# Tail of the MLP: loop order of the second layer's matmuls, the split of its ReLU between the Scalar and Vector engines, and the waits before the output layer

A Trainium2 kernel in raw Bass, reviewed for correctness before it was run.

## The reference

~~~python
import numpy as np
import jax
import jax.numpy as jnp
def _softmax(x, axis=-1):
    return jax.nn.softmax(x, axis=axis)
def _gelu(x):
    return jax.nn.gelu(x, approximate=True)
def _silu(x):
    return jax.nn.silu(x)
def _sigmoid(x):
    return jax.nn.sigmoid(x)
def _layernorm(x, axis=-1, eps=1e-05):
    m = jnp.mean(x, axis=axis, keepdims=True)
    v = jnp.var(x, axis=axis, keepdims=True)
    return (x - m) / jnp.sqrt(v + eps)
def _scatter_add(tgt, idx, src, axis=0):
    return tgt.at[idx].add(src)
def _segment_sum(src, seg, n):
    return jax.ops.segment_sum(src, seg, n)
kernel_name = 'mk_dlrm_tower_d1_rec_r8_d5c9ba'
def setup_inputs(seed: int=0):
    np.random.seed(seed)
    _w = jnp.asarray
    def _rec_inputs():
        import jax
        import jax.numpy as jnp
        _tk = jax.random.key(seed)
        dense_ctx = jax.random.normal(jax.random.fold_in(_tk, 190), (512, 16), jnp.float32)
        ids = jnp.stack([jax.random.randint(jax.random.fold_in(_tk, 200 + f), (512,), 0, v, jnp.int32) for f, v in enumerate([1250, 1250, 12500, 12500, 1250, 1000, 12500, 125000, 1250, 125000, 1000, 1000, 1000, 1000, 12500, 1000, 125000, 12500, 12500, 1000, 125000, 1250, 125000, 1000, 1250, 12500, 1000, 1250, 125000, 12500, 12500, 1250, 1000, 1250, 1250, 12500, 1000, 1250, 12500, 1000])], axis=1)
        tbl_0 = 0.05 * jax.random.normal(jax.random.fold_in(_tk, 500 + 0), (1250, 32), jnp.float32)
        tbl_1 = 0.05 * jax.random.normal(jax.random.fold_in(_tk, 500 + 1), (1250, 32), jnp.float32)
        tbl_2 = 0.05 * jax.random.normal(jax.random.fold_in(_tk, 500 + 2), (12500, 32), jnp.float32)
        tbl_3 = 0.05 * jax.random.normal(jax.random.fold_in(_tk, 500 + 3), (12500, 32), jnp.float32)
        tbl_4 = 0.05 * jax.random.normal(jax.random.fold_in(_tk, 500 + 4), (1250, 32), jnp.float32)
        tbl_5 = 0.05 * jax.random.normal(jax.random.fold_in(_tk, 500 + 5), (1000, 32), jnp.float32)
        tbl_6 = 0.05 * jax.random.normal(jax.random.fold_in(_tk, 500 + 6), (12500, 32), jnp.float32)
        tbl_7 = 0.05 * jax.random.normal(jax.random.fold_in(_tk, 500 + 7), (125000, 32), jnp.float32)
        tbl_8 = 0.05 * jax.random.normal(jax.random.fold_in(_tk, 500 + 8), (1250, 32), jnp.float32)
        tbl_9 = 0.05 * jax.random.normal(jax.random.fold_in(_tk, 500 + 9), (125000, 32), jnp.float32)
        tbl_10 = 0.05 * jax.random.normal(jax.random.fold_in(_tk, 500 + 10), (1000, 32), jnp.float32)
        tbl_11 = 0.05 * jax.random.normal(jax.random.fold_in(_tk, 500 + 11), (1000, 32), jnp.float32)
        tbl_12 = 0.05 * jax.random.normal(jax.random.fold_in(_tk, 500 + 12), (1000, 32), jnp.float32)
        tbl_13 = 0.05 * jax.random.normal(jax.random.fold_in(_tk, 500 + 13), (1000, 32), jnp.float32)
        tbl_14 = 0.05 * jax.random.normal(jax.random.fold_in(_tk, 500 + 14), (12500, 32), jnp.float32)
        tbl_15 = 0.05 * jax.random.normal(jax.random.fold_in(_tk, 500 + 15), (1000, 32), jnp.float32)
        tbl_16 = 0.05 * jax.random.normal(jax.random.fold_in(_tk, 500 + 16), (125000, 32), jnp.float32)
        tbl_17 = 0.05 * jax.random.normal(jax.random.fold_in(_tk, 500 + 17), (12500, 32), jnp.float32)
        tbl_18 = 0.05 * jax.random.normal(jax.random.fold_in(_tk, 500 + 18), (12500, 32), jnp.float32)
        tbl_19 = 0.05 * jax.random.normal(jax.random.fold_in(_tk, 500 + 19), (1000, 32), jnp.float32)
        tbl_20 = 0.05 * jax.random.normal(jax.random.fold_in(_tk, 500 + 20), (125000, 32), jnp.float32)
        tbl_21 = 0.05 * jax.random.normal(jax.random.fold_in(_tk, 500 + 21), (1250, 32), jnp.float32)
        tbl_22 = 0.05 * jax.random.normal(jax.random.fold_in(_tk, 500 + 22), (125000, 32), jnp.float32)
        tbl_23 = 0.05 * jax.random.normal(jax.random.fold_in(_tk, 500 + 23), (1000, 32), jnp.float32)
        tbl_24 = 0.05 * jax.random.normal(jax.random.fold_in(_tk, 500 + 24), (1250, 32), jnp.float32)
        tbl_25 = 0.05 * jax.random.normal(jax.random.fold_in(_tk, 500 + 25), (12500, 32), jnp.float32)
        tbl_26 = 0.05 * jax.random.normal(jax.random.fold_in(_tk, 500 + 26), (1000, 32), jnp.float32)
        tbl_27 = 0.05 * jax.random.normal(jax.random.fold_in(_tk, 500 + 27), (1250, 32), jnp.float32)
        tbl_28 = 0.05 * jax.random.normal(jax.random.fold_in(_tk, 500 + 28), (125000, 32), jnp.float32)
        tbl_29 = 0.05 * jax.random.normal(jax.random.fold_in(_tk, 500 + 29), (12500, 32), jnp.float32)
        tbl_30 = 0.05 * jax.random.normal(jax.random.fold_in(_tk, 500 + 30), (12500, 32), jnp.float32)
        tbl_31 = 0.05 * jax.random.normal(jax.random.fold_in(_tk, 500 + 31), (1250, 32), jnp.float32)
        tbl_32 = 0.05 * jax.random.normal(jax.random.fold_in(_tk, 500 + 32), (1000, 32), jnp.float32)
        tbl_33 = 0.05 * jax.random.normal(jax.random.fold_in(_tk, 500 + 33), (1250, 32), jnp.float32)
        tbl_34 = 0.05 * jax.random.normal(jax.random.fold_in(_tk, 500 + 34), (1250, 32), jnp.float32)
        tbl_35 = 0.05 * jax.random.normal(jax.random.fold_in(_tk, 500 + 35), (12500, 32), jnp.float32)
        tbl_36 = 0.05 * jax.random.normal(jax.random.fold_in(_tk, 500 + 36), (1000, 32), jnp.float32)
        tbl_37 = 0.05 * jax.random.normal(jax.random.fold_in(_tk, 500 + 37), (1250, 32), jnp.float32)
        tbl_38 = 0.05 * jax.random.normal(jax.random.fold_in(_tk, 500 + 38), (12500, 32), jnp.float32)
        tbl_39 = 0.05 * jax.random.normal(jax.random.fold_in(_tk, 500 + 39), (1000, 32), jnp.float32)
        _rk = jax.random.fold_in(_tk, 7)
        W_top1 = 0.0354441 * jax.random.normal(jax.random.fold_in(_tk, 801), (796, 512), jnp.float32)
        W_top2 = 0.0441942 * jax.random.normal(jax.random.fold_in(_tk, 802), (512, 256), jnp.float32)
        W_top3 = 0.0625 * jax.random.normal(jax.random.fold_in(_tk, 803), (256, 1), jnp.float32)
        b_top1 = jnp.zeros((512,), jnp.float32)
        b_top2 = jnp.zeros((256,), jnp.float32)
        return (dense_ctx, ids, tbl_0, tbl_1, tbl_2, tbl_3, tbl_4, tbl_5, tbl_6, tbl_7, tbl_8, tbl_9, tbl_10, tbl_11, tbl_12, tbl_13, tbl_14, tbl_15, tbl_16, tbl_17, tbl_18, tbl_19, tbl_20, tbl_21, tbl_22, tbl_23, tbl_24, tbl_25, tbl_26, tbl_27, tbl_28, tbl_29, tbl_30, tbl_31, tbl_32, tbl_33, tbl_34, tbl_35, tbl_36, tbl_37, tbl_38, tbl_39, W_top1, b_top1, W_top2, b_top2, W_top3)
    dense_ctx, ids, tbl_0, tbl_1, tbl_2, tbl_3, tbl_4, tbl_5, tbl_6, tbl_7, tbl_8, tbl_9, tbl_10, tbl_11, tbl_12, tbl_13, tbl_14, tbl_15, tbl_16, tbl_17, tbl_18, tbl_19, tbl_20, tbl_21, tbl_22, tbl_23, tbl_24, tbl_25, tbl_26, tbl_27, tbl_28, tbl_29, tbl_30, tbl_31, tbl_32, tbl_33, tbl_34, tbl_35, tbl_36, tbl_37, tbl_38, tbl_39, W_top1, b_top1, W_top2, b_top2, W_top3 = _rec_inputs()
    def _L0_rec_setup():
        import jax, jax.numpy as jnp
        import numpy as np
        NUM_FIELDS = 40
        EMBED_DIM = 32
        BATCH = 512
        NUM_PAIRS = NUM_FIELDS * (NUM_FIELDS - 1) // 2
        key = jax.random.key(seed)
        k1, k2 = jax.random.split(key)
        inputs = jax.random.normal(k1, (BATCH, NUM_FIELDS, EMBED_DIM), dtype=jnp.float32)
        std = (2.0 / (EMBED_DIM + EMBED_DIM)) ** 0.5
        bilinear_matrices = jax.random.normal(k2, (NUM_PAIRS, EMBED_DIM, EMBED_DIM), dtype=jnp.float32) * std
        return {'inputs': inputs, 'bilinear_matrices': bilinear_matrices}
    _L0_rec_all = _L0_rec_setup()
    _L0_rec_in = {k: v for k, v in _L0_rec_all.items() if k in ('bilinear_matrices',)}
    del _L0_rec_all
    return {'dense_ctx': dense_ctx, 'ids': ids, 'tbl_0': tbl_0, 'tbl_1': tbl_1, 'tbl_2': tbl_2, 'tbl_3': tbl_3, 'tbl_4': tbl_4, 'tbl_5': tbl_5, 'tbl_6': tbl_6, 'tbl_7': tbl_7, 'tbl_8': tbl_8, 'tbl_9': tbl_9, 'tbl_10': tbl_10, 'tbl_11': tbl_11, 'tbl_12': tbl_12, 'tbl_13': tbl_13, 'tbl_14': tbl_14, 'tbl_15': tbl_15, 'tbl_16': tbl_16, 'tbl_17': tbl_17, 'tbl_18': tbl_18, 'tbl_19': tbl_19, 'tbl_20': tbl_20, 'tbl_21': tbl_21, 'tbl_22': tbl_22, 'tbl_23': tbl_23, 'tbl_24': tbl_24, 'tbl_25': tbl_25, 'tbl_26': tbl_26, 'tbl_27': tbl_27, 'tbl_28': tbl_28, 'tbl_29': tbl_29, 'tbl_30': tbl_30, 'tbl_31': tbl_31, 'tbl_32': tbl_32, 'tbl_33': tbl_33, 'tbl_34': tbl_34, 'tbl_35': tbl_35, 'tbl_36': tbl_36, 'tbl_37': tbl_37, 'tbl_38': tbl_38, 'tbl_39': tbl_39, 'W_top1': W_top1, 'b_top1': b_top1, 'W_top2': W_top2, 'b_top2': b_top2, 'W_top3': W_top3, 'L0_rec_bilinear_matrices': _L0_rec_in['bilinear_matrices']}
def reference(dense_ctx, ids, tbl_0, tbl_1, tbl_2, tbl_3, tbl_4, tbl_5, tbl_6, tbl_7, tbl_8, tbl_9, tbl_10, tbl_11, tbl_12, tbl_13, tbl_14, tbl_15, tbl_16, tbl_17, tbl_18, tbl_19, tbl_20, tbl_21, tbl_22, tbl_23, tbl_24, tbl_25, tbl_26, tbl_27, tbl_28, tbl_29, tbl_30, tbl_31, tbl_32, tbl_33, tbl_34, tbl_35, tbl_36, tbl_37, tbl_38, tbl_39, W_top1, b_top1, W_top2, b_top2, W_top3, L0_rec_bilinear_matrices):
    import jax
    import jax.numpy as jnp
    def _L0_rec_ref(inputs, bilinear_matrices):
        import jax, jax.numpy as jnp
        import numpy as np
        NUM_FIELDS = 40
        EMBED_DIM = 32
        BATCH = 512
        NUM_PAIRS = NUM_FIELDS * (NUM_FIELDS - 1) // 2
        num_fields = inputs.shape[1]
        iidx, jidx = jnp.triu_indices(num_fields, k=1)
        xi = inputs[:, iidx, :]
        xj = inputs[:, jidx, :]
        out = jnp.einsum('bpd,pde,bpe->bp', xi, bilinear_matrices, xj)
        return out
    e = jnp.stack([tbl_0[ids[:, 0]], tbl_1[ids[:, 1]], tbl_2[ids[:, 2]], tbl_3[ids[:, 3]], tbl_4[ids[:, 4]], tbl_5[ids[:, 5]], tbl_6[ids[:, 6]], tbl_7[ids[:, 7]], tbl_8[ids[:, 8]], tbl_9[ids[:, 9]], tbl_10[ids[:, 10]], tbl_11[ids[:, 11]], tbl_12[ids[:, 12]], tbl_13[ids[:, 13]], tbl_14[ids[:, 14]], tbl_15[ids[:, 15]], tbl_16[ids[:, 16]], tbl_17[ids[:, 17]], tbl_18[ids[:, 18]], tbl_19[ids[:, 19]], tbl_20[ids[:, 20]], tbl_21[ids[:, 21]], tbl_22[ids[:, 22]], tbl_23[ids[:, 23]], tbl_24[ids[:, 24]], tbl_25[ids[:, 25]], tbl_26[ids[:, 26]], tbl_27[ids[:, 27]], tbl_28[ids[:, 28]], tbl_29[ids[:, 29]], tbl_30[ids[:, 30]], tbl_31[ids[:, 31]], tbl_32[ids[:, 32]], tbl_33[ids[:, 33]], tbl_34[ids[:, 34]], tbl_35[ids[:, 35]], tbl_36[ids[:, 36]], tbl_37[ids[:, 37]], tbl_38[ids[:, 38]], tbl_39[ids[:, 39]]], axis=1)
    z = _L0_rec_ref(e, L0_rec_bilinear_matrices)
    z = z.reshape(z.shape[0], -1)
    h = jnp.concatenate([z, dense_ctx], axis=1)
    h = jnp.maximum(h @ W_top1 + b_top1, 0.0)
    h = jnp.maximum(h @ W_top2 + b_top2, 0.0)
    y = h @ W_top3
    return y
_drawn_inputs = setup_inputs
def setup_inputs(seed=0):
    import zlib
    import numpy as np
    out = dict(_drawn_inputs(seed))
    spreads = {'b_top1': (0.0, 0.1), 'b_top2': (0.0, 0.1)}
    factors = {'tbl_0': 3.704,
     'tbl_1': 3.172,
     'tbl_2': 3.43,
     'tbl_3': 2.856,
     'tbl_4': 3.14,
     'tbl_5': 2.919,
     'tbl_6': 3.229,
     'tbl_7': 3.428,
     'tbl_8': 2.954,
     'tbl_9': 3.058,
     'tbl_10': 3.258,
     'tbl_11': 3.574,
     'tbl_12': 2.974,
     'tbl_13': 3.109,
     'tbl_14': 3.019,
     'tbl_15': 3.233,
     'tbl_16': 3.286,
     'tbl_17': 3.249,
     'tbl_18': 3.375,
     'tbl_19': 3.219,
     'tbl_20': 2.944,
     'tbl_21': 3.303,
     'tbl_22': 3.203,
     'tbl_23': 3.095,
     'tbl_24': 3.319,
     'tbl_25': 3.318,
     'tbl_26': 2.992,
     'tbl_27': 3.328,
     'tbl_28': 3.032,
     'tbl_29': 3.071,
     'tbl_30': 3.295,
     'tbl_31': 3.026,
     'tbl_32': 3.316,
     'tbl_33': 3.293,
     'tbl_34': 3.105,
     'tbl_35': 3.047,
     'tbl_36': 3.652,
     'tbl_37': 3.404,
     'tbl_38': 3.448,
     'tbl_39': 3.19}
    for name, (base, spread) in spreads.items():
        noise = np.random.default_rng([zlib.crc32(name.encode()), seed]).standard_normal(out[name].shape)
        drawn = base * np.exp(spread * noise) if base else spread * noise
        out[name] = jnp.asarray(drawn.astype(out[name].dtype))
    for name, factor in factors.items():
        out[name] = (out[name] * factor).astype(out[name].dtype)
    return out
~~~

## The kernel before

This version passed the check below.

~~~python
from contextlib import ExitStack
import numpy as np
import concourse.bass as bass
from concourse import mybir
F32 = mybir.dt.float32
I32 = mybir.dt.int32
I16 = mybir.dt.int16
BF16 = mybir.dt.bfloat16
ALU = mybir.AluOpType
ACT = mybir.ActivationFunctionType
P = 128
D = 32
FB = P // D
B = 512
BT = B // P
F = 40
NK = F // FB
F_PAIRS = F * (F - 1) // 2
DENSE = 16
N1, N2 = 512, 256
Y_TILES = FB
YB = B // Y_TILES
M1, M2 = N1 // P, N2 // P
ROWS = [1250, 1250, 12500, 12500, 1250, 1000, 12500, 125000, 1250, 125000, 1000, 1000, 1000, 1000, 12500, 1000, 125000,
        12500, 12500, 1000, 125000, 1250, 125000, 1000, 1250, 12500, 1000, 1250, 125000, 12500, 12500, 1250, 1000, 1250,
        1250, 12500, 1000, 1250, 12500, 1000]
OH_BLOCKS = (0, 1, 2, 4)
OH_ROWS = (1000, 1000, 1000, 1250)
OH_P = 125
OH_CHUNKS = [n // OH_P for n in OH_ROWS]
OH_FIRST = [sum(OH_CHUNKS[:j]) for j in range(len(OH_BLOCKS) + 1)]
TBL_PARTS = [(0, 2), (2, OH_FIRST[1])] + [(OH_FIRST[j], OH_FIRST[j + 1]) for j in range(1, len(OH_BLOCKS))]
PART_OF_BLOCK = [1 + j for j in range(len(OH_BLOCKS))]
OH_FIELDS = []
for _n in OH_ROWS:
    OH_FIELDS += [f for f in range(F) if ROWS[f] == _n and f not in OH_FIELDS][:FB]
OTHER_FIELDS = [f for f in range(F) if f not in OH_FIELDS]
SPLIT_AT = {(0, 3): 1, (1, 3): 2, (2, 7): 3}
WARM_UP = 11
ON_ACT = [(0, 3), (0, 6), (1, 5), (2, 3), (2, 6), (3, 1), (3, 4), (3, 7)]
ACT_MAKES_FIRST, ACT_MAKES_AFTER = 2, {0: 1, 1: 2, 2: 1, 3: 2}
assert len(ON_ACT) == ACT_MAKES_FIRST + sum(ACT_MAKES_AFTER.values())
ORDER = []
for _k in range(F // FB):
    _from = OH_FIELDS if _k in OH_BLOCKS else OTHER_FIELDS
    _n = len([f for f in ORDER if f in _from])
    ORDER += _from[_n:_n + FB]
assert sorted(ORDER) == list(range(F))
OWN_PAIRS = [[(3, 0), (0, 1), (1, 2), (2, 3)], [(2, 0), (3, 1)]]
OWN_ZERO = [[], [(2, 2), (3, 3)]]
OWN_WITH = {4: [], 5: [4, 5], 6: [], 7: [6, 7], 8: [], 9: [8, 9]}
TURNED = [k for k in range(NK) if len(OWN_WITH.get(k, [])) == 2]
TURNED_PAIRS = [[(1, 0), (2, 1), (3, 2), (0, 3)], [(0, 2), (1, 3)]]
TURNED_ZERO = [[], [(0, 0), (1, 1)]]
def own_pairs(k):
    return TURNED_PAIRS if k in TURNED else OWN_PAIRS
def own_zeros(k):
    return TURNED_ZERO if k in TURNED else OWN_ZERO
for _pairs in (OWN_PAIRS, TURNED_PAIRS):
    assert sorted(tuple(sorted(p)) for p in sum(_pairs, [])) == [(a, b) for a in range(FB) for b in range(a + 1, FB)]
assert len(set(sum(OWN_PAIRS + OWN_ZERO + TURNED_PAIRS + TURNED_ZERO, []))) == FB * FB
def tile_plan():
    tiles = []
    for k in range(NK):
        for own in OWN_WITH.get(k, [k]):
            tiles += [(own, None, own), (own, None, own)]
        tiles += [(k, s, i) for i in range(k) for s in range(FB)]
    return tiles
TILES = tile_plan()
NT = len(TILES)
NG = NT // 2
assert NT % 2 == 0
NBURST = -(-NT // FB)
BPC = D // FB
NC = -(-NBURST // BPC)
SHORT = NBURST - (NC - 1) * BPC
FIRST_SLOT = [k * (k - 1) // 2 + 2 * k for k in range(NK + 1)]
def chunk_of(m):
    return (0, m) if m < SHORT else (1 + (m - SHORT) // BPC, (m - SHORT) % BPC)
def ends_chunk(m):
    return m == NBURST - 1 or chunk_of(m)[0] != chunk_of(m + 1)[0]
def fields_of(t):
    k, s, i = TILES[t]
    if i == k:
        return [(u, ORDER[FB * k + s], ORDER[FB * k + u]) for s, u in own_pairs(k)[t % 2]]
    return [(u, ORDER[FB * k + s], ORDER[FB * i + u]) for u in range(FB)]
assert (sorted(tuple(sorted(p[1:])) for t in range(NT) for p in fields_of(t))
        == [(a, b) for a in range(F) for b in range(a + 1, F)])
E_RING, PROD_RING, DVE_RING, ACT_RING = 4, 6, 4, 2
XT_AFTER = {3: 3, 4: 5, 5: 6, 6: 10, 7: 10, 8: 14, 9: 14}
HOT_BEFORE = {("transpose", 0): [(0, 8)], ("group", 0): [(1, 2)], ("transpose", 1): [(1, 6)], ("group", 1): [(2, 2)],
              ("group", 2): [(2, 2)], ("transpose", 2): [(2, 4)], ("group", 7): [(3, 2)], ("group", 9): [(3, 2)],
              ("group", 10): [(3, 3)], ("group", 12): [(3, 3)]}
EARLY = [((0, 1), (27, 31, 35, 39, 41, 45, 49, 53)), ((2, 3), (57, 59, 63, 67, 70, 72, 74, 76)),
         ((4, 5), (83, 89, 91, 93, 95, 97, 99, 99))]
LATE = [(6, 0), (6, 1), (6, 2), (6, 3)]
W1_SPLIT = 2
W1_LOADS = {6: (0, W1_SPLIT), 7: (W1_SPLIT, NC)}
MLP_AT = 6
MLP_LOADS = 2 * 16
EARLY_MM = [(M1 * e + m, m, c, c == chunks[0], c == chunks[-1])
            for e, (chunks, _) in enumerate(EARLY) for m in range(M1) for c in chunks]
def step_plan():
    units = []
    g = 0
    for k in range(NK):
        own = len(OWN_WITH.get(k, [k]))
        units += [(k, list(range(g, g + own)))] if own else []
        units += [(k, [g + own + 2 * i, g + own + 1 + 2 * i]) for i in range(k)]
        g += own + 2 * k
    first = {k: min(g[0] for b, g in units if b == k) for k in range(NK)}
    early_at = [at for chunks, ats in EARLY for at in ats]
    assert all(len(ats) == M1 * len(chunks) for chunks, ats in EARLY)
    steps = [("transpose", 0), ("group", 0), ("transpose", 1), ("group", 1), ("group", 2), ("group", 3), ("transpose", 2)]
    bursts = 0
    early = 0
    for k, groups in units[3:]:
        steps += [("group", g) for g in groups]
        g = groups[-1]
        while 2 * bursts + 1 <= g - 3:
            steps.append(("burst", bursts))
            bursts += 1
        transpose_next = g >= first[k] + XT_AFTER.get(k + 1, NG) - 1 and ("transpose", k + 1) not in steps
        while early < len(early_at) and early_at[early] <= g:
            steps.append(("layer 1", early))
            early += 1
        if transpose_next and k + 1 < NK:
            steps.append(("transpose", k + 1))
    steps += [("burst", m) for m in range(bursts, NBURST)]
    steps += [("layer 1 late", n) for n in range(len(LATE))]
    with_hot = []
    chunks = [0] * len(OH_BLOCKS)
    for step in steps:
        for j, n in HOT_BEFORE.get(step, []):
            with_hot += [("hot", (j, c)) for c in range(chunks[j], chunks[j] + n)]
            chunks[j] += n
        with_hot.append(step)
    for j, k in enumerate(OH_BLOCKS):
        at = with_hot.index(("hot", (j, OH_CHUNKS[j] - 1)))
        assert at < with_hot.index(("transpose", k)) and (k == 0 or at > with_hot.index(("transpose", k - 1)))
    assert [k for what, k in with_hot if what == "transpose"] == list(range(NK))
    assert [j for what, j in with_hot if what == "layer 1"] == list(range(len(EARLY_MM)))
    return with_hot
STEPS = step_plan()
HOTS = [k for what, k in STEPS if what == "hot"]
assert sorted(HOTS) == [(j, c) for j in range(len(OH_BLOCKS)) for c in range(OH_CHUNKS[j])]
DVE_HOTS = [h for h in HOTS if h not in ON_ACT]
ACT_HOTS = [h for h in HOTS if h in ON_ACT]
def is_last_hot(h):
    return h[1] == OH_CHUNKS[h[0]] - 1
def slot_free(hots, n, ring):
    if n < ring:
        return None, 0
    h = hots[n - ring]
    return ("block", OH_BLOCKS[h[0]]) if is_last_hot(h) else ("used", len([i for i in hots[:n - ring + 1]
                                                                             if not is_last_hot(i)]))
def t_pairs():
    begin = next(g for what, g in STEPS[STEPS.index(("transpose", OH_BLOCKS[2])):] if what == "group")
    pair, before, last_in = [], [], {}
    ring = [0, 1]
    for g in range(NG):
        if g == begin:
            ring.append(2)
        pair.append(ring.pop(0))
        ring.append(pair[-1])
        before.append(last_in.get(pair[-1]))
        last_in[pair[-1]] = g
    return pair, before
PAIR, PAIR_BEFORE = t_pairs()
assert sorted(PAIR[-3:]) == [0, 1, 2]
BANK_OF = {OH_BLOCKS[1]: "ps_z", OH_BLOCKS[2]: "ps_t"}
def shared_bank_waits():
    waits = {}
    blocks = units = 0
    user = None
    for step in STEPS:
        what, k = step
        if what == "transpose" and k not in BANK_OF or what == "hot" and OH_BLOCKS[k[0]] not in BANK_OF:
            b = k if what == "transpose" else OH_BLOCKS[k[0]]
            if user != b:
                assert user is None
                waits[step] = (blocks, units)
                user = b
            if what == "transpose":
                blocks, user = b + 1, None
        elif what == "layer 1":
            unit, _, _, first, last = EARLY_MM[k]
            if first:
                assert user is None
                waits[step] = (blocks, units)
            user = None if last else "layer 1"
            units = unit + 1
    return waits
SHARED_BANK_WAITS = shared_bank_waits()
FREE = FB * SHORT
assert NT == FB * NBURST and FREE + DENSE <= D
def z_row(t, target):
    c, v = chunk_of(t // FB)
    return P * c + D * (t % FB) + FB * v + target
def dlrm_tower(nc, ids, ids_oh_rows, small_tables, tables, w_pairs, dense_t, w1, w2, vectors, out):
    ctx = ExitStack()
    with ctx:
        def sb(name, shape, dt=F32):
            return ctx.enter_context(nc.sbuf_tensor(name, shape, dt))
        def sem(name):
            return ctx.enter_context(nc.semaphore(name))
        idx = sb("idx", [P, BT * F], I32)
        emb = sb("emb", [P, E_RING, BT, P])
        tbl_oh = sb("tbl_oh", [P, OH_FIRST[-1] * FB * D])
        ramp = sb("ramp", [P, OH_FIRST[-1]])
        neg_ramp = sb("neg_ramp", [P, OH_FIRST[-1]])
        late_w = sb("late_w", [P, max(NC * N1 + M1 * N2, OH_FIRST[-1] * FB * D)])
        late_z = sb("late_z", [P, (NC + M1) * B])
        tbl_rest = late_w[:, 0:OH_FIRST[-1] * FB * D]
        tbl_last = sb("tbl_last", [P, OH_FIRST[-1] * FB * D], BF16)
        w1_sb = late_w[:, 0:NC * N1].rearrange("p (c n) -> p c n", c=NC)
        w2_sb = late_w[:, NC * N1:NC * N1 + M1 * N2].rearrange("p (c n) -> p c n", c=M1)
        ids_oh = sb("ids16", [P, len(OH_BLOCKS), FB, B], I16)
        zt = late_z[:, 0:NC * B].rearrange("p (c b) -> p c b", c=NC)
        h1_more = tbl_oh[:, 0:2 * M1 * B].rearrange("p (m b) -> p m b", m=2 * M1)
        h1_part = late_z[:, NC * B:(NC + M1) * B].rearrange("p (m b) -> p m b", m=M1)
        xt = sb("xt", [P, NK, B])
        hot_dve = sb("hot_dve", [P, DVE_RING, FB, B], BF16)
        hot_act = sb("hot_act", [P, ACT_RING, FB, B], BF16)
        w_sb = sb("w_sb", [P, FIRST_SLOT[NK] * P])
        prod = sb("prod", [P, PROD_RING, 2 * B])
        ones = sb("ones", [P, BPC * D])
        ident = sb("ident", [P, P])
        vec_sb = sb("vec_sb", [P, M2 + M1 + M2])
        w3_sb, b1_sb, b2_sb = vec_sb[:, 0:M2], vec_sb[:, M2:M2 + M1], vec_sb[:, M2 + M1:]
        h1 = prod[:, 0:2, :].rearrange("p r (h b) -> p (r h) b", b=B)
        h2 = prod[:, 2, :].rearrange("p (h b) -> p h b", b=B)
        y_sb = prod[:, 3, 0:YB]
        ps_t = [ctx.enter_context(nc.psum_tensor(f"ps_t{n}", [P, 2 * B], F32)) for n in range(3)]
        ps_z = ctx.enter_context(nc.psum_tensor("ps_z", [P, B], F32))
        ps_x = ctx.enter_context(nc.psum_tensor("ps_x", [P, B], F32))
        ps_block = {k: ps_z[:, :] if bank == "ps_z" else ps_t[2][:, 0:B] for k, bank in BANK_OF.items()}
        ps_late = [ps_t[PAIR[NG - 3 + m // 2]][:, m % 2 * B:(m % 2 + 1) * B] for m in range(M1)]
        ps_h2 = [ps_t[PAIR[NG - 1]][:, m * B:(m + 1) * B] for m in range(M2)]
        ids_in = sem("ids_in")
        gathered = [sem(f"gathered{k}") for k in range(NK)]
        w_in = [sem(f"w_in{k}") for k in range(NK)]
        mlp_in = sem("mlp_in")
        w1_in = {chunks: sem(f"w1_in{chunks[0]}") for chunks in W1_LOADS.values()}
        ident_zero, ident_made = sem("ident_zero"), sem("ident_made")
        ones_zero, ones_made = sem("ones_zero"), sem("ones_made")
        ramp_made = sem("ramp_made")
        neg_ramp_made = sem("neg_ramp_made")
        ids_oh_in = [sem(f"ids_oh_in{j}") for j in range(len(OH_BLOCKS))]
        tbl_in = [sem(f"tbl_in{n}") for n in range(len(TBL_PARTS))]
        tbl_rest_made, tbl_last_made = sem("tbl_rest_made"), sem("tbl_last_made")
        hot_made_dve, hot_made_act = sem("hot_made_dve"), sem("hot_made_act")
        hot_used_dve, hot_used_act = sem("hot_used_dve"), sem("hot_used_act")
        distance_made = sem("distance_made")
        dense_in = sem("dense_in")
        h1_early, h1_kept = sem("h1_early"), sem("h1_kept")
        h1_joined = sem("h1_joined")
        h1_added = sem("h1_added")
        transposed = sem("transposed")
        moved = sem("moved")
        t_made = sem("t_made")
        multiplied = sem("multiplied")
        summed = sem("summed")
        z_moved = sem("z_moved")
        h1_made, h1_act = sem("h1_made"), sem("h1_act")
        h2_made, h2_act, h2_dve = sem("h2_made"), sem("h2_act"), sem("h2_dve")
        y_made, y_moved, y_out = sem("y_made"), sem("y_moved"), sem("y_out")
        block = ctx.enter_context(nc.Block())
        def wait_slot(engine, hots, n, ring, used):
            what, count = slot_free(hots, n, ring)
            if what == "block":
                engine.wait_ge(transposed, count + 1)
            elif what == "used":
                engine.wait_ge(used, count)
        def upper_halves(words):
            return words.bitcast(BF16).rearrange("p (n half) -> p n half", half=2)[:, :, 1]
        def part_cols(n):
            return slice(TBL_PARTS[n][0] * FB * D, TBL_PARTS[n][1] * FB * D)
        def hot_rows(j):
            return slice(OH_FIRST[j], OH_FIRST[j + 1])
        @block.sync
        def _(sp):
            def load_weights(k):
                cols = slice(FIRST_SLOT[k] * P, FIRST_SLOT[k + 1] * P)
                sp.dma_start(w_sb[:, cols], w_pairs[:, cols]).then_inc(w_in[k], 16)
            def load_small_tables(n):
                sp.dma_start(tbl_oh[:, part_cols(n)], small_tables[:, part_cols(n)]).then_inc(tbl_in[n], 16)
            def load_small_ids(j):
                sp.dma_start(ids_oh[:, j, :, :].rearrange("p f b -> p (f b)"),
                             ids_oh_rows[j:j + 1, :].broadcast_to([P, FB * B])).then_inc(ids_oh_in[j], 16)
            load_small_ids(0)
            load_small_tables(0)
            load_small_tables(1)
            load_small_ids(1)
            load_small_tables(2)
            load_weights(0)
            load_small_ids(2)
            load_small_tables(3)
            load_weights(1)
            load_weights(2)
            load_weights(3)
            load_small_ids(3)
            load_small_tables(4)
            for k in range(4, NK):
                sp.wait_ge(transposed, k - 2)
                load_weights(k)
                if k == MLP_AT:
                    sp.wait_ge(transposed, OH_BLOCKS[-1] + 1)
                    sp.dma_start(w2_sb, w2.rearrange("(c p) n -> p c n", p=P)).then_inc(mlp_in, 16)
                    sp.wait_ge(z_moved, 1)
                    sp.dma_start(zt[FREE:FREE + DENSE, 0, :], dense_t).then_inc(dense_in, 16)
                    sp.dma_start(vec_sb[:, :], vectors).then_inc(mlp_in, 16)
                if k in W1_LOADS:
                    c0, c1 = W1_LOADS[k]
                    sp.dma_start(w1_sb[:, c0:c1, :],
                                 w1[c0 * P:c1 * P, :].rearrange("(c p) n -> p c n", p=P)).then_inc(w1_in[c0, c1], 16)
            sp.wait_ge(y_moved, 1)
            sp.dma_start(out.rearrange("(q b) o -> q (o b)", q=Y_TILES), y_sb[0::D, :]).then_inc(y_out, 16)
            sp.wait_ge(y_out, 16)
        looked_up = [k for k in range(NK) if k not in OH_BLOCKS]
        @block.gpsimd
        def _(pool):
            nc.gpsimd.memset(ident[:, :], 0.0).then_inc(ident_zero, 1)
            pool.wait_ge(ident_zero, 1)
            nc.gpsimd.affine_select(out=ident[:, :], in_=ident[:, :], compare_op=ALU.not_equal, fill=1.0,
                                    base=0, pattern=[[-1, P]], channel_multiplier=1).then_inc(ident_made, 1)
            for j in range(len(OH_BLOCKS)):
                nc.gpsimd.iota(ramp[:, hot_rows(j)], pattern=[[1, OH_CHUNKS[j]]], base=0,
                               channel_multiplier=OH_CHUNKS[j], allow_small_or_imprecise_dtypes=True).then_inc(ramp_made, 1)
            pool.wait_ge(ids_in, 16)
            for n, k in enumerate(looked_up):
                if n >= E_RING:
                    pool.wait_ge(transposed, looked_up[n - E_RING] + 1)
                for u in range(FB):
                    field = ORDER[FB * k + u]
                    for t in range(BT):
                        at = t * F + field
                        nc.gpsimd.indirect_dma_start(
                            emb[:, n % E_RING, t, u * D:(u + 1) * D], None, tables[field],
                            bass.IndirectOffsetOnAxis(ap=idx[:, at:at + 1], axis=0)).then_inc(gathered[k], 16)
            for n in range((len(EARLY) - 1) * M1):
                m = n % M1
                pool.wait_ge(h1_kept, M1 + n + 1)
                if n >= M1:
                    pool.wait_ge(h1_joined, n - M1 + 1)
                nc.gpsimd.tensor_tensor(h1_part[:, m, :], h1_part[:, m, :], h1_more[:, n, :],
                                        ALU.add).then_inc(h1_joined, 1)
        GATHERED = FB * BT * 16
        @block.scalar
        def _(act):
            def one_hot(n):
                j, c = ACT_HOTS[n]
                if n == 0 or ACT_HOTS[n - 1][0] != j:
                    act.wait_ge(ids_oh_in[j], 16)
                wait_slot(act, ACT_HOTS, n, ACT_RING, hot_used_act)
                o = hot_act[:, n % ACT_RING, :, :]
                at = OH_FIRST[j] + c
                nc.scalar.activation(o, ids_oh[:, j, :, :], ACT.Abs, bias=neg_ramp[:, at:at + 1]).then_inc(distance_made, 1)
                act.wait_ge(distance_made, n + 1)
                nc.scalar.activation(o, o, ACT.Relu, bias=1.0, scale=-1.0).then_inc(hot_made_act, 1)
            act.dma_start(idx[:, :], ids).then_inc(ids_in, 16)
            act.wait_ge(ramp_made, len(OH_BLOCKS))
            nc.scalar.activation(neg_ramp[:, :], ramp[:, :], ACT.Copy, scale=-1.0).then_inc(neg_ramp_made, 1)
            act.wait_ge(neg_ramp_made, 1)
            act_hots = 0
            for _ in range(ACT_MAKES_FIRST):
                one_hot(act_hots)
                act_hots += 1
            for what, k in STEPS:
                if what == "transpose":
                    act.wait_ge(transposed, k + 1)
                    nc.scalar.activation(xt[:, k, :], ps_block.get(k, ps_x[:, :]), ACT.Copy).then_inc(moved, 1)
                    for _ in range(ACT_MAKES_AFTER.get(k, 0)):
                        one_hot(act_hots)
                        act_hots += 1
                elif what == "burst" and ends_chunk(k):
                    c = chunk_of(k)[0]
                    act.wait_ge(summed, k + 1)
                    nc.scalar.activation(zt[:, c, :], ps_z[:, :], ACT.Copy).then_inc(z_moved, 1)
                elif what == "layer 1" and EARLY_MM[k][4]:
                    unit, m = EARLY_MM[k][:2]
                    act.wait_ge(mlp_in, MLP_LOADS)
                    act.wait_ge(h1_early, unit + 1)
                    if unit >= M1:
                        nc.scalar.activation(h1_more[:, unit - M1, :], ps_x[:, :], ACT.Copy).then_inc(h1_kept, 1)
                    else:
                        nc.scalar.activation(h1_part[:, unit, :], ps_x[:, :], ACT.Identity,
                                             bias=b1_sb[:, unit:unit + 1]).then_inc(h1_kept, 1)
            for m in range(M1):
                act.wait_ge(h1_added, m + 1)
                nc.scalar.activation(h1[:, m, :], h1_part[:, m, :], ACT.Relu).then_inc(h1_act, 1)
            act.wait_ge(h2_made, 1)
            nc.scalar.activation(h2[:, 0, :], ps_h2[0], ACT.Relu, bias=b2_sb[:, 0:1]).then_inc(h2_act, 1)
        @block.vector
        def _(dve):
            def one_hot(n):
                j, c = DVE_HOTS[n]
                if n == 0 or DVE_HOTS[n - 1][0] != j:
                    dve.wait_ge(ids_oh_in[j], 16)
                wait_slot(dve, DVE_HOTS, n, DVE_RING, hot_used_dve)
                at = OH_FIRST[j] + c
                nc.vector.tensor_scalar(hot_dve[:, n % DVE_RING, :, :], ids_oh[:, j, :, :],
                                        ramp[:, at:at + 1], None, ALU.is_equal).then_inc(hot_made_dve, 1)
            def split_part(n):
                cols = part_cols(n)
                dve.wait_ge(tbl_in[n], 16)
                nc.vector.tensor_tensor(tbl_rest[:, cols], tbl_oh[:, cols], upper_halves(tbl_oh[:, cols]),
                                        ALU.subtract).then_inc(tbl_rest_made, 1)
                dve.wait_ge(tbl_rest_made, n + 1)
                nc.vector.tensor_tensor(tbl_last[:, cols], tbl_rest[:, cols], upper_halves(tbl_rest[:, cols]),
                                        ALU.subtract).then_inc(tbl_last_made, 1)
            nc.vector.memset(ones[:, :], 0.0).then_inc(ones_zero, 1)
            dve.wait_ge(ones_zero, 1)
            for g in range(FB):
                nc.vector.memset(ones[g * D:(g + 1) * D, g::D + FB], 1.0).then_inc(ones_made, 1)
            dve.wait_ge(ramp_made, len(OH_BLOCKS))
            one_hot(0)
            split_part(0)
            one_hot(1)
            split_part(1)
            one_hot(2)
            for what, k in STEPS:
                if what == "hot":
                    if k in DVE_HOTS:
                        n = DVE_HOTS.index(k) + DVE_RING - 1
                        if n < len(DVE_HOTS):
                            one_hot(n)
                    if k in SPLIT_AT:
                        split_part(PART_OF_BLOCK[SPLIT_AT[k]])
                elif what == "group":
                    g = k
                    kb, _, i = TILES[2 * g]
                    if i == kb:
                        dve.wait_ge(moved, kb + 1)
                    dve.wait_ge(t_made, g + 1)
                    if g >= PROD_RING:
                        dve.wait_ge(summed, (g - PROD_RING) // 2 + 1)
                    nc.vector.tensor_tensor(prod[:, g % PROD_RING, :].rearrange("p (i b) -> p i b", i=2),
                                            ps_t[PAIR[g]][:, :].rearrange("p (i b) -> p i b", i=2),
                                            xt[:, i:i + 1, :].broadcast_to([P, 2, B]), ALU.mult).then_inc(multiplied, 1)
            for m in range(M1):
                dve.wait_ge(h1_joined, (len(EARLY) - 2) * M1 + m + 1)
                dve.wait_ge(h1_made, m + 1)
                nc.vector.tensor_tensor(h1_part[:, m, :], ps_late[m], h1_part[:, m, :],
                                        ALU.add).then_inc(h1_added, 1)
            dve.wait_ge(mlp_in, MLP_LOADS)
            dve.wait_ge(h2_made, 2)
            nc.vector.tensor_scalar(h2[:, 1, :], ps_h2[1], b2_sb[:, 1:2], 0.0,
                                    ALU.add, ALU.max).then_inc(h2_dve, 1)
            dve.wait_ge(y_made, 1)
            nc.vector.tensor_copy(y_sb, ps_z[:, 0:YB]).then_inc(y_moved, 1)
        @block.tensor
        def _(pe):
            pe.wait_ge(ident_made, 1)
            for _ in range(WARM_UP):
                nc.tensor.matmul(ps_t[0][:, 0:P], ident[:, :], ident[:, :], start=True, stop=True)
            blocks_begun = []
            for what, k in STEPS:
                if what == "hot":
                    j, c = k
                    if k in ACT_HOTS:
                        n = ACT_HOTS.index(k)
                        hot, made, used = hot_act[0:OH_P, n % ACT_RING, :, :], hot_made_act, hot_used_act
                    else:
                        n = DVE_HOTS.index(k)
                        hot, made, used = hot_dve[0:OH_P, n % DVE_RING, :, :], hot_made_dve, hot_used_dve
                    bank = ps_block.get(OH_BLOCKS[j], ps_x[:, :])
                    if (j, c) == (0, TBL_PARTS[1][0]):
                        pe.wait_ge(tbl_last_made, 2)
                    if c == 0:
                        pe.wait_ge(tbl_last_made, PART_OF_BLOCK[j] + 1 if j else 1)
                        blocks, units = SHARED_BANK_WAITS.get(("hot", k), (0, 0))
                        if blocks:
                            pe.wait_ge(moved, blocks)
                    pe.wait_ge(made, n + 1)
                    cols = slice((OH_FIRST[j] + c) * FB * D, (OH_FIRST[j] + c + 1) * FB * D)
                    parts = [upper_halves(tbl_oh[0:OH_P, cols]), upper_halves(tbl_rest[0:OH_P, cols]), tbl_last[0:OH_P, cols]]
                    for part, values in enumerate(parts):
                        for s in range(FB):
                            last = nc.tensor.matmul(bank[s * D:(s + 1) * D, :], values[:, s * D:(s + 1) * D],
                                                    hot[:, s, :],
                                                    start=(c == 0 and part == 0), stop=(is_last_hot(k) and part == 2))
                    last.then_inc(transposed if is_last_hot(k) else used, 1)
                elif what == "transpose" and k not in OH_BLOCKS:
                    blocks, units = SHARED_BANK_WAITS[what, k]
                    if blocks:
                        pe.wait_ge(moved, blocks)
                    if units:
                        pe.wait_ge(h1_kept, units)
                    pe.wait_ge(gathered[k], GATHERED)
                    for t in range(BT):
                        last = nc.tensor.transpose(ps_x[:, t * P:(t + 1) * P],
                                                   emb[:, looked_up.index(k) % E_RING, t, :], ident[:, :])
                    last.then_inc(transposed, 1)
                elif what == "group":
                    g = k
                    if PAIR_BEFORE[g] is not None:
                        pe.wait_ge(multiplied, PAIR_BEFORE[g] + 1)
                    elif PAIR[g] == 2:
                        pe.wait_ge(moved, OH_BLOCKS[2] + 1)
                    kk, _, i = TILES[2 * g]
                    if kk not in blocks_begun:
                        blocks_begun.append(kk)
                        pe.wait_ge(w_in[kk], 16)
                        pe.wait_ge(moved, kk + 1)
                    for half in range(2):
                        o = ps_t[PAIR[g]][:, half * B:(half + 1) * B]
                        if i == kk:
                            at = (FIRST_SLOT[kk] + half) * P
                            for s, u in own_pairs(kk)[half] + own_zeros(kk)[half]:
                                last = nc.tensor.matmul(o[u * D:(u + 1) * D, :],
                                                        w_sb[s * D:(s + 1) * D, at + u * D:at + (u + 1) * D],
                                                        xt[s * D:(s + 1) * D, kk, :], start=True, stop=True)
                        else:
                            s = TILES[2 * g + half][1]
                            at = (FIRST_SLOT[kk] + 2 + i) * P
                            last = nc.tensor.matmul(o, w_sb[s * D:(s + 1) * D, at:at + P], xt[s * D:(s + 1) * D, kk, :],
                                                    start=True, stop=True)
                    last.then_inc(t_made, 1)
                elif what == "burst":
                    m = k
                    if m == 0:
                        pe.wait_ge(ones_made, FB)
                        pe.wait_ge(moved, OH_BLOCKS[1] + 1)
                    pe.wait_ge(multiplied, min(2 * m + 2, NG))
                    c, v = chunk_of(m)
                    if v == 0 and c >= 1:
                        pe.wait_ge(z_moved, c)
                    for t in range(FB * m, min(FB * (m + 1), NT)):
                        q = t % FB
                        last = nc.tensor.matmul(ps_z[q * D:(q + 1) * D, :], ones[:, v * D:(v + 1) * D],
                                                prod[:, t // 2 % PROD_RING, t % 2 * B:(t % 2 + 1) * B],
                                                start=(v == 0), stop=ends_chunk(m))
                    last.then_inc(summed, 1)
                elif what == "layer 1 late":
                    c, m = LATE[k]
                    pe.wait_ge(multiplied, NG - 2 + m // 2)
                    pe.wait_ge(z_moved, c + 1)
                    for q in range(FB):
                        last = nc.tensor.matmul(ps_late[m][q * D:(q + 1) * D, :],
                                                w1_sb[:, c, m * P + q * D:m * P + (q + 1) * D], zt[:, c, :],
                                                start=True, stop=True)
                    last.then_inc(h1_made, 1)
                elif what == "layer 1":
                    unit, m, c, first, is_last = EARLY_MM[k]
                    if first:
                        pe.wait_ge(moved, SHARED_BANK_WAITS[what, k][0])
                        pe.wait_ge(w1_in[(0, W1_SPLIT) if c < W1_SPLIT else (W1_SPLIT, NC)], 16)
                        if c == 0:
                            pe.wait_ge(dense_in, 16)
                        if unit >= 1:
                            pe.wait_ge(h1_kept, unit)
                    pe.wait_ge(z_moved, c + 1)
                    for q in range(FB):
                        last = nc.tensor.matmul(ps_x[q * D:(q + 1) * D, :],
                                                w1_sb[:, c, m * P + q * D:m * P + (q + 1) * D], zt[:, c, :],
                                                start=first, stop=is_last)
                    if is_last:
                        last.then_inc(h1_early, 1)
            pe.wait_ge(multiplied, NG)
            pe.wait_ge(mlp_in, MLP_LOADS)
            for c in range(M1):
                pe.wait_ge(h1_act, c + 1)
                for m in range(M2):
                    last = nc.tensor.matmul(ps_h2[m], w2_sb[:, c, m * P:(m + 1) * P], h1[:, c, :],
                                            start=(c == 0), stop=(c == M1 - 1))
                    if c == M1 - 1:
                        last.then_inc(h2_made, 1)
            pe.wait_ge(h2_act, 1)
            pe.wait_ge(h2_dve, 1)
            for c in range(M2):
                for q in range(Y_TILES):
                    last = nc.tensor.matmul(ps_z[q * D:q * D + 1, 0:YB], w3_sb[:, c:c + 1], h2[:, c, q * YB:(q + 1) * YB],
                                            start=(c == 0), stop=(c == M2 - 1), tile_position=(0, q * D))
            last.then_inc(y_made, 1)
def pair_index():
    i, j = np.triu_indices(F, k=1)
    at = np.zeros((F, F), np.int64)
    at[i, j] = np.arange(F_PAIRS)
    return at
def laid_out_weights(w):
    at = pair_index()
    o = np.zeros((FB, D, FIRST_SLOT[NK], FB, D), w.dtype)
    for k in range(NK):
        for i in range(k + 1):
            pairs = ([(half, s, u) for half in range(2) for s, u in own_pairs(k)[half]] if i == k
                     else [(2 + i, s, u) for s in range(FB) for u in range(FB)])
            for slot, s, u in pairs:
                src, tgt = ORDER[FB * k + s], ORDER[FB * i + u]
                o[s, :, FIRST_SLOT[k] + slot, u, :] = w[at[tgt, src]].T if tgt < src else w[at[src, tgt]]
    return o.reshape(P, FIRST_SLOT[NK] * P)
def laid_out_w1(w1):
    at = pair_index()
    o = np.zeros((NC * P, w1.shape[1]), w1.dtype)
    for t in range(NT):
        for u, src, tgt in fields_of(t):
            o[z_row(t, u)] = w1[at[min(src, tgt), max(src, tgt)]]
    o[FREE:FREE + DENSE] = w1[F_PAIRS:]
    return o
def laid_out_small_tables(tables):
    t = np.zeros((P, OH_FIRST[-1], FB, D), tables[0].dtype)
    for j, n in enumerate(OH_CHUNKS):
        rows = np.stack(tables[FB * j:FB * j + FB]).reshape(FB, OH_P, n, D)
        t[0:OH_P, OH_FIRST[j]:OH_FIRST[j + 1]] = rows.transpose(1, 2, 0, 3)
    return t.reshape(P, OH_FIRST[-1] * FB * D)
def low_halves(ids):
    assert max(OH_ROWS) < 2 ** 15
    return np.ascontiguousarray(np.ascontiguousarray(ids).view(np.int16)[:, ::2])
def kernel(**inputs):
    import concourse.bacc as bacc
    from concourse.bass_utils import run_bass_kernel_spmd
    a = {n: np.asarray(v) for n, v in inputs.items()}
    w_pairs = laid_out_weights(a["L0_rec_bilinear_matrices"])
    arrays = {
        "ids": np.ascontiguousarray(a["ids"].reshape(BT, P, F).transpose(1, 0, 2)).reshape(P, BT * F),
        "ids_oh": low_halves(a["ids"].T[OH_FIELDS]).reshape(len(OH_BLOCKS), FB * B),
        "small_tables": laid_out_small_tables([a[f"tbl_{f}"] for f in OH_FIELDS]),
        "w_pairs": w_pairs,
        "dense_t": np.ascontiguousarray(a["dense_ctx"].T),
        "w1": laid_out_w1(a["W_top1"]),
        "w2": a["W_top2"],
        "vectors": np.concatenate([a["W_top3"].reshape(M2, P).T, a["b_top1"].reshape(M1, P).T,
                                   a["b_top2"].reshape(M2, P).T], axis=1),
    }
    for f in OTHER_FIELDS:
        arrays[f"tbl_{f}"] = a[f"tbl_{f}"]
    nc = bacc.Bacc("TRN2", target_bir_lowering=False, num_devices=1)
    ap = {n: nc.dram_tensor(n, v.shape, mybir.dt.from_np(v.dtype), kind="ExternalInput").ap() for n, v in arrays.items()}
    out = nc.dram_tensor("y", (B, 1), F32, kind="ExternalOutput").ap()
    dlrm_tower(nc, ap["ids"], ap["ids_oh"], ap["small_tables"], {f: ap[f"tbl_{f}"] for f in OTHER_FIELDS},
               ap["w_pairs"],
               ap["dense_t"], ap["w1"], ap["w2"], ap["vectors"], out)
    r = run_bass_kernel_spmd(nc, [arrays], core_ids=[0])
    return r.results[0]["y"]
~~~

## The change

The change shortens the serial tail after the first hidden layer. The second layer now finishes output half 0 before it starts half 1, so the Scalar engine's bias and ReLU of half 0 run under the matmuls of half 1. The bias and ReLU of half 1 are shared: the Scalar engine takes the first 256 batch columns and the Vector engine takes the other 256. The output layer starts on half 0 as soon as that half is in SBUF and waits for half 1 only before its second accumulation step.

~~~diff
--- before.py
+++ after.py
@@ -390,8 +390,10 @@
                 act.wait_ge(h1_added, m + 1)
                 nc.scalar.activation(h1[:, m, :], h1_part[:, m, :], ACT.Relu).then_inc(h1_act, 1)
             act.wait_ge(h2_made, 1)
             nc.scalar.activation(h2[:, 0, :], ps_h2[0], ACT.Relu, bias=b2_sb[:, 0:1]).then_inc(h2_act, 1)
+            act.wait_ge(h2_made, 2)
+            nc.scalar.activation(h2[:, 1, 0:B // 2], ps_h2[1][:, 0:B // 2], ACT.Relu, bias=b2_sb[:, 1:2]).then_inc(h2_act, 1)
         @block.vector
         def _(dve):
             def one_hot(n):
                 j, c = DVE_HOTS[n]
@@ -444,9 +446,9 @@
                 nc.vector.tensor_tensor(h1_part[:, m, :], ps_late[m], h1_part[:, m, :],
                                         ALU.add).then_inc(h1_added, 1)
             dve.wait_ge(mlp_in, MLP_LOADS)
             dve.wait_ge(h2_made, 2)
-            nc.vector.tensor_scalar(h2[:, 1, :], ps_h2[1], b2_sb[:, 1:2], 0.0,
+            nc.vector.tensor_scalar(h2[:, 1, B // 2:B], ps_h2[1][:, B // 2:B], b2_sb[:, 1:2], 0.0,
                                     ALU.add, ALU.max).then_inc(h2_dve, 1)
             dve.wait_ge(y_made, 1)
             nc.vector.tensor_copy(y_sb, ps_z[:, 0:YB]).then_inc(y_moved, 1)
         @block.tensor
@@ -558,18 +560,20 @@
                     if is_last:
                         last.then_inc(h1_early, 1)
             pe.wait_ge(multiplied, NG)
             pe.wait_ge(mlp_in, MLP_LOADS)
-            for c in range(M1):
-                pe.wait_ge(h1_act, c + 1)
-                for m in range(M2):
+            for m in range(M2):
+                for c in range(M1):
+                    if m == 0:
+                        pe.wait_ge(h1_act, c + 1)
                     last = nc.tensor.matmul(ps_h2[m], w2_sb[:, c, m * P:(m + 1) * P], h1[:, c, :],
                                             start=(c == 0), stop=(c == M1 - 1))
-                    if c == M1 - 1:
-                        last.then_inc(h2_made, 1)
+                last.then_inc(h2_made, 1)
             pe.wait_ge(h2_act, 1)
-            pe.wait_ge(h2_dve, 1)
             for c in range(M2):
+                if c == 1:
+                    pe.wait_ge(h2_act, 2)
+                    pe.wait_ge(h2_dve, 1)
                 for q in range(Y_TILES):
                     last = nc.tensor.matmul(ps_z[q * D:q * D + 1, 0:YB], w3_sb[:, c:c + 1], h2[:, c, q * YB:(q + 1) * YB],
                                             start=(c == 0), stop=(c == M2 - 1), tile_position=(0, q * D))
             last.then_inc(y_made, 1)
~~~

## The check

The check is the build for the chip, then a run in the instruction-level simulator with its race detector on. The run must end, and the outputs must be finite and agree with the reference within bounds. The ways it can end:

A. it passes
B. a data race: two accesses to the same memory (SBUF, PSUM or DRAM) that nothing orders, a PSUM bank conflict among them
C. a semaphore race: a wait that different increments can meet, or an increment or clear that is not ordered with a wait and can change what the wait sees
D. deadlock or hang: instructions wait on each other for ever, whether the build finds the cycle, the simulator stops, or the run times out
E. NaN or inf turns up in an output or on the way
F. wrong values: finite, but they differ from the reference by more than the check allows
G. a read of memory that was never written or still holds another tile's data, or an access out of bounds
H. the build refuses the kernel: no space, an operand or instruction that the hardware rules do not allow, or a check of the builder such as low-precision accumulation
I. the chip stops the program with an error

## The review, before the run

**PSUM bank of `ps_h2[1]` (highest risk).** `ps_h2` is `ps_t[PAIR[NG - 1]][:, m * B:(m + 1) * B]`. With B = 512 in fp32, each half is 2048 bytes per partition, which is exactly one bank. The PE writes `ps_h2[1]` and signals through the second `last.then_inc(h2_made, 1)`.

Two engines now read that bank. ACT runs `act.wait_ge(h2_made, 2)` and reads `ps_h2[1][:, 0:B // 2]`. DVE runs `dve.wait_ge(h2_made, 2)` and reads `ps_h2[1][:, B // 2:B]`. Both start from the same increment, both cover all 128 partitions, and neither waits for the other. `h2_act` and `h2_dve` are waited on only by the PE.

The columns are disjoint, but the bank and all four quadrants are shared. The Trainium skill's page "PSUM — Partial Sum Buffer" counts a ScalarE read against a VectorE read of one bank and quadrant as a collision, even at disjoint columns.

The timing gives no relief. ACT's work on half 0 fits under the four fp32 matmuls of half 1, so ACT is already parked at the wait when `h2_made` reaches 2. Each engine then streams 256 elements per partition at once.

The old code gave each bank one reader: ACT took `ps_h2[0]` and DVE took `ps_h2[1]`. The rest of the kernel keeps different engines' accesses to one bank ordered, or on separate banks: `SHARED_BANK_WAITS`, the wait on `moved` before burst 0, and one bank per `ps_late[m]`. The earlier pass is therefore no evidence that two unordered readers of one bank are tolerated. The open question is whether the detector counts two reads as a bank conflict.

**PE against ACT on `ps_h2`.** ACT reads `ps_h2[0]` after `h2_made` = 1 while the PE writes `ps_h2[1]`. These are different banks, so this is safe.

**Second-layer accumulation.** For each m, c runs 0 to 3 with `start=(c == 0)` and `stop=(c == M1 - 1)`, in its own bank. The `h1_act` waits 1 to 4 all occur under m = 0, and m = 1 follows on the same engine. `multiplied >= NG` (100) frees the bank pair first. This is safe.

**Counts.** `h2_made` gets 2 increments; the waits are 1 and 2 on ACT and 2 on DVE. `h2_act` gets 2; the PE waits for 1 before c = 0 and for 2 before c = 1. `h2_dve` gets 1 and is awaited once. Each semaphore has one incrementing engine, in order.

**Deadlock.** The PE issues all eight second-layer matmuls before its first wait on `h2_act`. ACT and DVE need only `h2_made`, then the PE continues to `y_made`. There is no cycle.

**`h2` in SBUF.** It occupies `prod[:, 2, :]`, last filled by group 98 and read by burst 49. Both writers wait on `h2_made`, which follows `multiplied >= NG` and all bursts. The two writers cover columns 0–255 and 256–511 of half 1, with no gap or overlap. The PE reads half 0 after `h2_act` 1 and half 1 after both engines have signalled.

**`ps_z` for the output layer.** NT = 200, NG = 100, NBURST = 50, NC = 7. The late layer-1 step waited for `z_moved` 7, so the last copy out of `ps_z` is done. Starting c = 0 earlier touches only this bank. Each q has its own quadrant, so its `start` clears no other q's bits. DVE reads after `y_made`.

**Operands and numerics.** `b2_sb[:, 1:2]` is loaded under `mlp_in`, which ACT has already awaited. ReLU with bias equals the add and max used by DVE. Slices, shapes and dtypes agree, the ACT output is fp32 SBUF, and no unwritten byte is read.

The least trusted place is the pair of unordered half-bank reads of `ps_h2[1]`.

A 0.27, B 0.67, C 0.01, D 0.01, E 0.005, F 0.01, G 0.005, H 0.01, I 0.01

Forecast: B

## The result

The version failed with a data race.

~~~text
PsumBankConflict: PSUM bank conflict (core 0): Activation READ(ps_t2) and the earlier DVE READ(ps_t2) both use PSUM bank 5, partitions 0-31, and nothing orders them: the earlier instruction is DVE instruction #146 and engine Activation is only synchronized with DVE instructions through #145. Two engines may not access one 2048-byte PSUM bank within the same 32-partition quadrant at the same time, reads included and whether or not their bytes overlap (here partitions 0-127 on DVE and 0-127 on Activation): the bank is one single-ported RAM per partition and the hardware does not arbitrate. On trn2 the NEFF runs to completion and NRT reports TRAINIUM_NC_ERROR_TYPE_PSUM_COLLISION (NRT_EXEC_COMPLETED_WITH_ERR, code 1004), a colliding read can return corrupted data and a colliding Activation or DVE write is mostly dropped; measured for every pairing of a PE write, an Activation read or write and a DVE read or write in one block, clean across quadrants and across banks. Order the two with a semaphore wait, or put them on different banks. (neuron-cc's scheduler fences such pairs, in a pass concourse does not run; Tile serializes the accesses to each PSUM bank.)
Prior Instruction I-930 : DVE TensorScalarPtr wait:S[h2_made]>=2 out=[dt.float32@prod_set+2816:[[6144, 128], [1, 256]]] in=[dt.float32@ps_t2_set+768:[[1024, 128], [1, 256]], dt.float32@vec_sb_set+7:[[8, 128], [1, 1]], 0] op0=AluOpType.add reverse0=False op1=AluOpType.max reverse1=False apply_transpose=False is_tensor_scalar_addr=False is_scalar_tensor_tensor=False is_tensor_tensor_scan=False negate_second_output=False  update:S[h2_dve]++1
Current Instruction I-530 : ACT Activation wait:S[h2_made]>=2 out=[dt.float32@prod_set+2560:[[6144, 128], [1, 256]]] in=[dt.float32@ps_t2_set+512:[[1024, 128], [1, 256]], dt.float32@vec_sb_set+7:[[8, 128], [1, 1]], 1, 0] func=ActivationFunctionType.Relu  update:S[h2_act]++1
~~~

## The repair

A later version passed the same check. Against the failing version:

~~~diff
--- before.py
+++ after.py
@@ -237,6 +237,8 @@
         ps_block = {k: ps_z[:, :] if bank == "ps_z" else ps_t[2][:, 0:B] for k, bank in BANK_OF.items()}
         ps_late = [ps_t[PAIR[NG - 3 + m // 2]][:, m % 2 * B:(m % 2 + 1) * B] for m in range(M1)]
         ps_h2 = [ps_t[PAIR[NG - 1]][:, m * B:(m + 1) * B] for m in range(M2)]
+        assert M2 == 2
+        L2_PARTS = [(0, slice(0, B), ps_h2[0]), (1, slice(0, B // 2), ps_h2[1]), (1, slice(B // 2, B), ps_late[0])]
         ids_in = sem("ids_in")
         gathered = [sem(f"gathered{k}") for k in range(NK)]
         w_in = [sem(f"w_in{k}") for k in range(NK)]
@@ -391,8 +393,9 @@
                 nc.scalar.activation(h1[:, m, :], h1_part[:, m, :], ACT.Relu).then_inc(h1_act, 1)
             act.wait_ge(h2_made, 1)
             nc.scalar.activation(h2[:, 0, :], ps_h2[0], ACT.Relu, bias=b2_sb[:, 0:1]).then_inc(h2_act, 1)
-            act.wait_ge(h2_made, 2)
-            nc.scalar.activation(h2[:, 1, 0:B // 2], ps_h2[1][:, 0:B // 2], ACT.Relu, bias=b2_sb[:, 1:2]).then_inc(h2_act, 1)
+            act.wait_ge(h2_made, 3)
+            _, cols, bank = L2_PARTS[2]
+            nc.scalar.activation(h2[:, 1, cols], bank[:, cols], ACT.Relu, bias=b2_sb[:, 1:2]).then_inc(h2_act, 1)
         @block.vector
         def _(dve):
             def one_hot(n):
@@ -447,7 +450,8 @@
                                         ALU.add).then_inc(h1_added, 1)
             dve.wait_ge(mlp_in, MLP_LOADS)
             dve.wait_ge(h2_made, 2)
-            nc.vector.tensor_scalar(h2[:, 1, B // 2:B], ps_h2[1][:, B // 2:B], b2_sb[:, 1:2], 0.0,
+            _, cols, bank = L2_PARTS[1]
+            nc.vector.tensor_scalar(h2[:, 1, cols], bank[:, cols], b2_sb[:, 1:2], 0.0,
                                     ALU.add, ALU.max).then_inc(h2_dve, 1)
             dve.wait_ge(y_made, 1)
             nc.vector.tensor_copy(y_sb, ps_z[:, 0:YB]).then_inc(y_moved, 1)
@@ -561,19 +565,20 @@
                         last.then_inc(h1_early, 1)
             pe.wait_ge(multiplied, NG)
             pe.wait_ge(mlp_in, MLP_LOADS)
-            for m in range(M2):
+            for n, (m, cols, bank) in enumerate(L2_PARTS):
                 for c in range(M1):
-                    if m == 0:
+                    if n == 0:
                         pe.wait_ge(h1_act, c + 1)
-                    last = nc.tensor.matmul(ps_h2[m], w2_sb[:, c, m * P:(m + 1) * P], h1[:, c, :],
+                    last = nc.tensor.matmul(bank[:, cols], w2_sb[:, c, m * P:(m + 1) * P], h1[:, c, cols],
                                             start=(c == 0), stop=(c == M1 - 1))
                 last.then_inc(h2_made, 1)
             pe.wait_ge(h2_act, 1)
             for c in range(M2):
-                if c == 1:
-                    pe.wait_ge(h2_act, 2)
-                    pe.wait_ge(h2_dve, 1)
                 for q in range(Y_TILES):
+                    if (c, q) == (1, 0):
+                        pe.wait_ge(h2_dve, 1)
+                    if (c, q) == (1, Y_TILES // 2):
+                        pe.wait_ge(h2_act, 2)
                     last = nc.tensor.matmul(ps_z[q * D:q * D + 1, 0:YB], w3_sb[:, c:c + 1], h2[:, c, q * YB:(q + 1) * YB],
                                             start=(c == 0), stop=(c == M2 - 1), tile_position=(0, q * D))
             last.then_inc(y_made, 1)
~~~

## Which parts matter

Each of these was run through the same check:

- only the part of the repair at lines 240 to 240 (from `ids_in = sem("ids_in")`) of the failing version: failed with a data race, as before
- only the part of the repair at lines 573 to 577 (from `if c == 1:`) of the failing version: failed with a data race, as before
- the repair without its part at lines 394 to 395 (from `act.wait_ge(h2_made, 2)`) of the failing version: failed with a data race, as before
- the repair without its part at lines 450 to 450 (from `nc.vector.tensor_scalar(h2[:, 1, B // 2:B], ps_h2[1][:, B // 2:B], b2_`) of the failing version: failed with a data race ("RaceCondition: Single-core race (core 0) / WRITE(prod) without proper synchronization with prior op WRITE(prod) which is DVE instruction #146, but this WRITE is only synchronized with DVE instructions through #145. / Prior Instruction I-930 : DVE TensorScalarPtr wait:S[h2_made]>=2 out=[dt.float32@prod_set+2816:[[6144, 128], [1, 256]]] in=[dt.float32@ps_t2_set+768:[[1024, 128], [1, 256]], dt.float32@vec_sb_set+7:[[8, 128], [1, 1]], 0] op0=AluOpType.add reverse0=False op1=AluOpType.max reverse1=False apply_transpose=False is_tensor_scalar_addr=False is_sca")
- the repair without its part at lines 564 to 568 (from `for m in range(M2):`) of the failing version: deadlocked ("DeadlockException: Deadlock detected! / simulate(): machine quiescent with 15 timeline(s) still parked — deadlock: /   core 0 I-2277: parked on DeviceAcquire { device: Engine { engine: PE, component: WAIT_STAGE }, role: OTHER, parts: DeviceParts { mask: 65535, mode: 0 } }")
- the repair without its part at lines 573 to 577 (from `if c == 1:`) of the failing version: passed the check

## Why

**The fault.** The change gives one PSUM bank two readers on different engines with no order between them. On ACT:

`act.wait_ge(h2_made, 2)`, then an activation that reads `ps_h2[1][:, 0:B // 2]`.

On DVE:

`dve.wait_ge(h2_made, 2)`, then a `tensor_scalar` that reads `ps_h2[1][:, B // 2:B]`.

**The arithmetic.** `ps_h2[1]` is columns 512–1023 of `ps_t[PAIR[NG - 1]]`, which the message names as `ps_t2`. Three pairs of `2 * B` fp32 take two banks each, so `ps_t2` has banks 4 and 5, and offsets 512 and 768 both lie in bank 5. The printed input patterns `ps_t2_set+512` and `ps_t2_set+768` each cover 128 partitions × 256 elements. The bytes are disjoint; the bank and all quadrants are shared.

**The missing order.** Both engines wait on the same PE increment and neither waits on the other's read. The message's numbers can be counted. DVE issues 1 + 4 memsets, 26 one-hots (34 less 8 on ACT), 10 split instructions, 100 group products and 4 adds: 145 in all. The next, #146, is the `tensor_scalar`. ACT last learned of DVE through `act.wait_ge(h1_added, m + 1)` with m = 3, which is #145. `h2_dve` is awaited only by the PE.

**The repair.** `L2_PARTS` cuts half 1 into two accumulation groups. Columns 0–255 stay in `ps_h2[1]` and go to DVE. Columns 256–511 go to `ps_late[0]` and to ACT. `assert sorted(PAIR[-3:]) == [0, 1, 2]` makes `ps_late[0]` a different pair, so the two reads use different banks.

Reusing `ps_late[0]` is ordered: DVE's read of it increments `h1_added`, ACT waits for that before its `h1_act` increment, and the PE waits for `h1_act` under `n == 0`. The accesses are really separated, so this cures the fault and does not merely silence the check.

**What the runs decide.**
- The definitions alone (line 240) leave the race: nothing uses them yet.
- Without the ACT part (394–395), both engines still read `ps_h2[1]`, and the race remains.
- Without the DVE part (450), DVE and ACT both write columns 256–511 of `h2[:, 1, :]`. That is the reported WRITE/WRITE race on `prod`.
- Without the PE part (564–568), the PE makes its two `h2_made` increments, then passes `h2_act` 1, and later reaches its wait for `h2_act` 2. ACT's wait for `h2_made` 3 stands before its second `h2_act` increment. No third `h2_made` exists, so ACT never passes and the PE waits on ACT. The tool line shows the PE parked but names no semaphore; the chain is read from the code.
- Without 573–577 the check passes. The finer waits on `h2_dve` and `h2_act` inside the `q` loop therefore have no part in the cure; the coarser waits at `c == 1` suffice.

So the ACT, DVE and PE parts are needed together, with the definition they use. The failing change's loop order over `m` and its early start of c = 0 are not at fault.

**Not settled.** A smaller repair would add `act.wait_ge(h2_dve, 1)` before ACT's second read, as the tool's "Order the two with a semaphore wait" suggests; not run. It would make the two reads serial and give up the overlap the split was for. No run shows how far the two reads overlap in time.

## On a chip

It would do harm on a chip if the two reads overlap, which is likely since both are released by the same increment. The Trainium skill's page "PSUM — Partial Sum Buffer" reports ScalarE-read against VectorE-read of one bank and quadrant, disjoint columns included, as a measured collision with status 1004, in which the readers mostly get wrong data, with fewer wrong elements for smaller footprints than a whole bank. This kernel was not run on a chip here.

## The review in hindsight

The forecast was right, and for the right cause. The deciding step was to compute that one half is exactly one bank and then to note: "Both start from the same increment, both cover all 128 partitions, and neither waits for the other." The check that `h2_act` and `h2_dve` are awaited only by the PE closed the last possible order.

Two small weaknesses remain. "ACT is already parked at the wait when `h2_made` reaches 2" is given without numbers, and the verdict does not need it: the tool's objection is that nothing orders the reads. The 0.27 left on a pass came from the open question whether two reads count, although the check's class for a data race names a PSUM bank conflict and the cited page counts reads against reads.

The review could have gone one step further by counting which DVE instruction ACT was last ordered after: the fourth add, by `h1_added`.

## What to carry to other kernels

When work on a PSUM tile is split between ScalarE and VectorE, compare banks and quadrants, not columns: accesses to disjoint columns of one bank and quadrant collide when they overlap in time, and two reads count. Look for a wait, direct or through a third engine, by one engine on the other's access to that bank (ACT's earlier wait on `h1_added` was a wait on DVE and did not order these reads); a shared wait on the producer releases both together and orders nothing between them. Splitting by bank lets the two reads overlap, but here the producer, both consumers and the semaphore counts had to change together, as the partial repairs that raced or deadlocked show.
